# A change to a kernel

A Trainium2 kernel in Tile for eight cores. Each change is traced through the code before it is run; then its result is given, and at the end why.

## The inputs

From the reference program:

~~~python
kernel_name = 'mk_conv_seq_d2_conv_nchw96_r2_13c71b'
~~~

The reference program's inputs, by name, type and shape, before any split over the cores:

~~~text
x: bfloat16 [16, 48, 32, 32]
L0_conv_fc1_w: bfloat16 [48, 48]
L0_conv_fc1_b: bfloat16 [48]
L0_conv_fc1_s: bfloat16 [48]
L0_conv_fc1_t: bfloat16 [48]
L0_conv_ew: bfloat16 [96, 96]
L0_conv_eb: bfloat16 [96]
L0_conv_es: bfloat16 [96]
L0_conv_et: bfloat16 [96]
L0_conv_fc2_w: bfloat16 [48, 96]
L0_conv_fc2_b: bfloat16 [48]
L0_conv_fc2_s: bfloat16 [48]
L0_conv_fc2_t: bfloat16 [48]
L1_conv_w_f: bfloat16 [192, 96, 3, 3]
L1_conv_b_f: bfloat16 [192]
L1_conv_w_b: bfloat16 [192, 96, 3, 3]
L1_conv_b_b: bfloat16 [192]
L1_conv_w_proj: bfloat16 [48, 96]
L1_conv_gamma: bfloat16 [48]
L1_conv_beta: bfloat16 [48]
~~~

## The kernel

This version passes the check below.

~~~python
import numpy as np
from concourse import mybir
import concourse.bass as bass
F32 = mybir.dt.float32
BF = mybir.dt.bfloat16
U32 = mybir.dt.uint32
U16 = mybir.dt.uint16
AF = mybir.ActivationFunctionType
OP = mybir.AluOpType
AX = mybir.AxisListType
def input_shard_spec():
    return {"x": (("core_a", "core_b", "hbm"), None, None, None)}
def _consts():
    p = np.arange(128)
    eye = np.eye(128, dtype=np.float32)
    off = {}
    cols = []
    n = 0
    def put(name, a):
        nonlocal n
        off[name] = (n, n + a.shape[1])
        cols.append(a.astype(np.float32))
        n += a.shape[1]
    put("I", eye)
    put("IH", 0.5 * eye)
    put("IQ", 0.25 * eye)
    put("ONE", np.ones((128, 128)))
    i2 = (p[:, None] % 64 == np.arange(64)[None]).astype(np.float32)
    put("NEG", -64.0 * i2)
    put("I2", i2)
    put("BO", -0.5 * (p[:, None] // 64 == p[None] // 64))
    put("MK", np.repeat((p[:, None] % 8 == np.arange(8)[None]).astype(np.float32), 64, axis=1))
    sel = np.zeros((128, 8, 128), np.float32)
    for q in range(128):
        sel[q, (q % 64) // 8, (q // 64) * 64:(q // 64) * 64 + 64] = 1
    nA = n
    put("SEL", sel.reshape(128, 1024))
    r = np.zeros((128, 2, 128), np.float32)
    r[np.arange(48), 0, np.arange(48)] = 1
    r[np.arange(48), 1, 64 + np.arange(48)] = 1
    put("R", r.reshape(128, 256))
    cb = np.concatenate(cols, 1)
    import ml_dtypes
    cb = cb.astype(ml_dtypes.bfloat16)
    cmb = ((p[:, None] % 64 == p[None] % 64) & (p[:, None] % 64 < 48)) / 16.0
    cf = np.concatenate([eye, (p % 64)[:, None], cmb], 1).astype(np.float32)
    return cb, off, cf, nA
def kernel(tc, ins, outs):
    nc = tc.nc
    out = outs[0][:, :, :, :]
    pe, act, dve, pool, sp = nc.tensor, nc.scalar, nc.vector, nc.gpsimd, nc.sync
    ET = mybir.EngineType
    cbn, off, cfn, nA = _consts()
    cbd = nc.inline_tensor(cbn, "kcb")
    cfd = nc.inline_tensor(cfn, "kcf")
    idd = [nc.dram_tensor("idx_scratch%d" % i, (2, 4096), BF) for i in range(2)]
    ins = {k: v[tuple(slice(None) for _ in v.shape)] for k, v in ins.items()}
    x = ins["x"]
    with tc.tile_pool(name="c", bufs=1) as cp, tc.tile_pool(name="w", bufs=2) as wp, \
            tc.tile_pool(name="za", bufs=2, space=bass.MemoryType.PSUM) as zap, \
            tc.tile_pool(name="zb", bufs=2, space=bass.MemoryType.PSUM) as zbp, \
            tc.tile_pool(name="pw", bufs=1, space=bass.MemoryType.PSUM) as pw_pool, \
            tc.tile_pool(name="ps", bufs=3, space=bass.MemoryType.PSUM) as pp, \
            tc.manual_schedule(engines={ET.PE, ET.Activation, ET.DVE, ET.Pool, ET.SP}):
        def ps(name):
            return pp.tile([128, 512], F32, name=name, tag="w")
        def psa(name):
            return zap.tile([128, 512], F32, name=name, tag="za")
        def psb(name):
            return zbp.tile([128, 512], F32, name=name, tag="zb")
        act.preload_act_table_set("sqrt_and_others")
        x2 = cp.tile([96, 2, 32, 32], BF, name="x2")
        xs = x.rearrange("b c h w -> c b (h w)")
        sp.dma_start(out=x2[0:48].rearrange("c b h w -> c b (h w)"), in_=xs)
        act.dma_start(out=x2[48:96].rearrange("c b h w -> c b (h w)"), in_=xs)
        cb = cp.tile([128, cbn.shape[1]], BF, name="cb")
        fw = cp.tile([48, 48], BF, name="fw")
        cf = cp.tile([128, cfn.shape[1]], F32, name="cf")
        prm = {}
        late = []
        def pcol(name, key, rows, n):
            t_ = cp.tile([128, 1], BF, name="prm_" + name)
            prm[name] = t_
            if len(rows) == 2:
                dve.memset(t_[:], 0.0)
            for r0 in rows:
                sp.dma_start(out=t_[r0:r0 + n], in_=ins[key].unsqueeze(1))
        x1 = cp.tile([128, 32, 2, 34], BF, name="x1")
        hs = cp.tile([128, 32, 2, 34], BF, name="hs")
        WX = cp.tile([128, 3, 4, 128], BF, name="WX")
        WH = cp.tile([128, 3, 4, 128], BF, name="WH")
        BT = cp.tile([128, 2, 8, 128], BF, name="BT")
        WcT = cp.tile([98, 3, 128], BF, name="WcT")
        xw = cp.tile([98, 2, 8, 2, 64], BF, name="xw")
        F = cp.tile([96, 2, 128], BF, name="F")
        PJ = cp.tile([128, 2, 128], BF, name="PJ")
        xn = cp.tile([128, 2, 8, 48], F32, name="xn")
        ysb = cp.tile([128, 2, 16, 32], BF, name="ysb")
        xg = cp.tile([128, 2, 16, 32], BF, name="xg")
        dm = cp.tile([128, 512], BF, name="dm")
        wpj = cp.tile([48, 128], BF, name="wpj")
        snd = cp.tile([128, 2], F32, name="snd")
        mh = cp.tile([128, 1], F32, name="mh")
        dve.memset(dm[:], 0.0)
        dve.memset(WX[:], 0.0)
        dve.memset(WH[:], 0.0)
        sp.dma_start(out=fw[:], in_=ins["L0_conv_fc1_w"])
        pcol("fs", "L0_conv_fc1_s", (0,), 48)
        pcol("fb", "L0_conv_fc1_b", (0,), 48)
        pcol("ft", "L0_conv_fc1_t", (0,), 48)
        sp.dma_start(out=cb[:, 0:nA], in_=cbd[:, 0:nA])
        sp.dma_start(out=cf[:], in_=cfd[:])
        ewt = cp.tile([96, 96], BF, name="ewt")
        sp.dma_start(out=ewt[:], in_=ins["L0_conv_ew"])
        pcol("es", "L0_conv_es", (0,), 96)
        pcol("eb", "L0_conv_eb", (0,), 96)
        pcol("et", "L0_conv_et", (0,), 96)
        wraw = cp.tile([128, 4 * 864], BF, name="wraw")
        for d, k in enumerate(("L1_conv_w_f", "L1_conv_w_b")):
            src = ins[k].rearrange("(g o) i a b -> o g (i a b)", g=4)
            dst = wraw[:].rearrange("p (g f) -> p g f", g=4)
            sp.dma_start(out=dst[64 * d:64 * d + 48], in_=src)
        sp.dma_start(out=cb[:, nA:], in_=cbd[:, nA:])
        f2w = cp.tile([48, 96], BF, name="f2w")
        sp.dma_start(out=f2w[:], in_=ins["L0_conv_fc2_w"])
        pcol("s2", "L0_conv_fc2_s", (0, 64), 48)
        pcol("b2", "L0_conv_fc2_b", (0, 64), 48)
        pcol("t2", "L0_conv_fc2_t", (0, 64), 48)
        dve.memset(wpj[:], 0.0)
        sp.dma_start(out=wpj[:].rearrange("o (d c) -> o d c", d=2)[:, :, 0:48],
                     in_=ins["L1_conv_w_proj"].rearrange("o (d c) -> o d c", d=2))
        for d, k in enumerate(("L1_conv_b_f", "L1_conv_b_b")):
            bsrc = ins[k].rearrange("(u g o) -> u g o", u=1, g=4)
            sp.dma_start(out=WX[48:49, 1, :, 64 * d:64 * d + 48], in_=bsrc)
            sp.dma_start(out=WX[49:50, 1, 2, 64 * d:64 * d + 48], in_=bsrc[:, 2])
        pcol("ga", "L1_conv_gamma", (0, 64), 48)
        pcol("be", "L1_conv_beta", (0, 64), 48)
        def C(name, rows=slice(None)):
            a, b = off[name]
            return cb[rows, a:b]
        def P(name, n=128):
            return prm[name][0:n]
        I = C("I")
        IF = cf[:, 0:128]
        jcol = cf[:, 128:129]
        CMB = cf[:, 129:257]
        warm = pw_pool.tile([128, 512], F32, name="warm")
        def dummy(k=1, n=208):
            for _ in range(k):
                pe.matmul(warm[:, 0:n], lhsT=dm[:, 0:128], rhs=dm[:, 0:n], start=True, stop=True)
        whl = cp.tile([96, 3, 98], BF, name="whl")
        Cc = wp.tile([112, 64], F32, name="Cc")
        dve.memset(whl[:, 1, 96:98], 0.0)
        dve.memset(Cc[:], 0.0)
        dve.memset(snd[:], 0.0)
        dve.memset(mh[:], -0.5)
        pool.memset(xw[96:98].rearrange("p a b c d -> p (a b c d)").bitcast(U32), 0x3F803F80)
        pool.memset(WcT[:, :, 96:128], 0.0)
        pool.memset(BT[:, :, :, 96:128], 0.0)
        pool.memset(F[:].rearrange("p a b -> p (a b)").bitcast(U32), 0)
        pool.memset(x1[32:64].rearrange("p a b c -> p (a b c)").bitcast(U32), 0x3F003F00)
        pool.memset(PJ[:].rearrange("p a b -> p (a b)").bitcast(U32), 0)
        pool.memset(ysb[96:128].rearrange("p a b c -> p (a b c)").bitcast(U32), 0)
        def pads(t_):
            v_ = t_[:].rearrange("p s b w -> p (s b) w")
            pool.memset(v_[0:128, :, 0:34:33], 0.0)
        dummy(k=18)
        x2v = x2[:].rearrange("c b (wr r) (wc k) -> c b wr r wc k", wr=4, wc=4)
        WR = [(0, 3), (1, 2)]
        def xwcopy(hf, w, fn):
            for b in range(2):
                o_ = xw[0:96, hf, 4 * b:4 * b + 4, w, :].rearrange("p q (r k) -> p r q k", r=8)
                fn(o_, x2v[:, b, WR[hf][w]])
        xwcopy(0, 0, dve.tensor_copy)
        xwcopy(0, 1, act.copy)
        xwcopy(1, 0, pool.tensor_copy)
        xwcopy(1, 1, pool.tensor_copy)
        pads(x1)
        pads(hs)
        weffb = cp.tile([48, 49], F32, name="weffb")
        dve.tensor_scalar(weffb[:, 0:48], fw[:], P("fs", 48), None, OP.mult)
        dve.tensor_scalar(weffb[:, 48:49], P("fb", 48), P("fs", 48), P("ft", 48), OP.mult, OP.add)
        whm = cp.tile([48, 98], BF, name="whm")
        dve.tensor_copy(whm[:, 0:48], weffb[:, 0:48])
        dve.tensor_copy(whm[:, 96:97], weffb[:, 48:49])
        dve.tensor_tensor(whm[:, 48:96], weffb[:, 0:48], whm[:, 0:48], OP.subtract)
        dve.tensor_tensor(whm[:, 97:98], weffb[:, 48:49], whm[:, 96:97], OP.subtract)
        pw = ps("pw")
        pe.matmul(pw[0:98, 0:48], lhsT=whm[:], rhs=I[0:48, 0:48], start=True, stop=True)
        W1T = cp.tile([98, 48], BF, name="W1T")
        act.copy(W1T[:], pw[0:98, 0:48])
        def pair_ap(hf, p, k=98):
            return xw[0:k, hf, p].rearrange("p w n -> p (w n)")
        ss = cp.tile([128, 2, 8], F32, name="ss")
        mx = cp.tile([128, 2, 8], F32, name="mx")
        rn = cp.tile([128, 2, 8], F32, name="rn")
        sqv = cp.tile([128, 2, 8], F32, name="sqv")
        nods, sqs, Dqs, xnTs, Gs = [], [], [], [], [[], []]
        for hf in range(2):
            nd = ps("nd")
            ndv = nd[:, 0:384].rearrange("p (q c) -> p q c", q=8)
            for p in range(8):
                pe.matmul(ndv[:, p], lhsT=pair_ap(hf, p), rhs=W1T[:], start=(p == 0), stop=True, skip_group_check=True)
            sq = wp.tile([128, 384], F32, name="sq")
            act.activation(sq[:], nd[:, 0:384], AF.Square)
            nods.append(ndv)
            sqs.append(sq)
        def norms(hf):
            dve.tensor_reduce(ss[:, hf], sqs[hf][:].rearrange("p (q c) -> p q c", q=8), AX.X, OP.add)
            dve.tensor_scalar(mx[:, hf], ss[:, hf], 1e-24, None, OP.max)
            dve.tensor_scalar(sqv[:, hf], ss[:, hf], 1e24, 1.0, OP.mult, OP.min)
            act.activation(mx[:, hf], mx[:, hf], AF.Sqrt)
            Dq = wp.tile([128, 8, 64], BF, name="Dq")
            pool.tensor_tensor(Dq[:], C("I2").unsqueeze(1).to_broadcast([128, 8, 64]),
                               sqv[:, hf].unsqueeze(2).to_broadcast([128, 8, 64]), OP.mult)
            Dqs.append(Dq)
        def normalize(hf):
            dve.reciprocal(rn[:, hf], mx[:, hf])
            for j in range(2):
                q = slice(4 * j, 4 * j + 4)
                dve.tensor_tensor(xn[:, hf, q], nods[hf][:, q], rn[:, hf, q].unsqueeze(2).to_broadcast([128, 4, 48]), OP.mult)
        def transp(hf):
            xnT = [[wp.tile([128, 4, 64], F32, name="xnT%d%d" % (j, w)) for w in range(2)] for j in range(2)]
            for j in range(2):
                pts = [(psa, psb)[j]("pt") for w in range(2)]
                for p in range(4):
                    for w in range(2):
                        r = slice(64 * w, 64 * w + 64)
                        ptv = pts[w][:, 0:256].rearrange("p (q n) -> p q n", q=4)
                        pe.matmul(ptv[64 * w:64 * w + 48, p], lhsT=xn[r, hf, 4 * j + p, :], rhs=IF[r, r], start=True, stop=True)
                for w in range(2):
                    r = slice(64 * w, 64 * w + 48)
                    (act.copy if w == 0 or hf == 1 else dve.tensor_copy)(
                        xnT[j][w][r], pts[w][r, 0:256].rearrange("p (q n) -> p q n", q=4))
            xnTs.append(xnT)
        def gram_pre(hf, j):
            G = (ps, psb)[hf]("G")
            Gv = G[:, 0:256].rearrange("p (q m) -> p q m", q=4)
            pe.matmul(Gv, lhsT=I, rhs=C("NEG").unsqueeze(1).to_broadcast([128, 4, 64]), start=True, stop=False, skip_group_check=True)
            Gs[hf].append(Gv)
        def gram_dq(hf, j):
            pe.matmul(Gs[hf][j], lhsT=C("BO"), rhs=Dqs[hf][:, 4 * j:4 * j + 4], start=False, stop=False, skip_group_check=True)
        def gram(hf, j):
            for p in range(4):
                for w in range(2):
                    a = xnTs[hf][j][w][64 * w:64 * w + 48, p]
                    pe.matmul(Gs[hf][j][64 * w:64 * w + 64, p], lhsT=a, rhs=a, start=False, stop=True, skip_group_check=True)
        esb = cp.tile([96, 1], F32, name="esb")
        pe1 = ps("pe1")
        eT = cp.tile([48, 3, 96], F32, name="eT")
        wc = cp.tile([96, 3, 49], F32, name="wc")
        bA = cp.tile([96, 1], F32, name="bA")
        for j in range(2):
            pe.matmul(pe1[0:48, j * 96:j * 96 + 96], lhsT=ewt[:, 48 * j:48 * j + 48], rhs=I[0:96, 0:96], start=True, stop=True)
        dummy(k=3)
        norms(0)
        act.copy(eT[:, 2], pe1[0:48, 0:96])
        act.copy(eT[:, 1], pe1[0:48, 96:192])
        pool.tensor_tensor(eT[:, 0], eT[:, 2], eT[:, 1], OP.subtract)
        esf = cp.tile([96, 1], F32, name="esf")
        pool.tensor_copy(esf[:], P("es", 96))
        pool.tensor_scalar(esb[:], P("eb", 96), P("es", 96), P("et", 96), OP.mult, OP.add)
        normalize(0)
        norms(1)
        transp(0)
        pe2 = ps("pe2")
        for j in range(3):
            pe.matmul(pe2[0:96, 49 * j:49 * j + 49], lhsT=eT[:, j], rhs=weffb[:], start=True, stop=True)
        act.activation(wc[:].rearrange("p a b -> p (a b)"), pe2[0:96, 0:147], AF.Identity, scale=esf[:])
        act.preload_act_table_set("gelu_and_others")
        for j in range(2):
            gram_pre(0, j)
            gram_dq(0, j)
        normalize(1)
        for j in range(2):
            gram(0, j)
        pool.tensor_copy(whl[:, :, 0:48], wc[:, :, 0:48])
        pool.tensor_tensor(whl[:, :, 48:96], wc[:, :, 0:48], whl[:, :, 0:48], OP.subtract)
        pool.tensor_tensor(bA[:], wc[:, 2, 48:49], esb[:], OP.add)
        for j in (0, 2):
            pool.tensor_copy(whl[:, j, 96:97], bA[:])
            pool.tensor_tensor(whl[:, j, 97:98], bA[:], whl[:, j, 96:97], OP.subtract)
        ibs, v8s, i8s = [], [], []
        OH1 = cp.tile([128, 8, 512], BF, name="OH1")
        idxB = cp.tile([128, 2, 8, 512], BF, name="idxB")
        Ds = [None, None]
        idxTs = [None, None]
        for hf in range(2):
            v8s.append(cp.tile([128, 8, 8], F32, name="v8_%d" % hf))
            i8s.append(cp.tile([128, 8, 8], U32, name="i8_%d" % hf))
        def topk(hf, p, lag=1):
            if p < 8:
                dve.max(v8s[hf][:, p], Gs[hf][p // 4][:, p % 4])
            if p >= lag:
                dve.max_index(i8s[hf][:, p - lag], v8s[hf][:, p - lag], Gs[hf][(p - lag) // 4][:, (p - lag) % 4])
        def indices(hf):
            ib = wp.tile([128, 64], BF, name="ib")
            dve.tensor_copy(ib[:], i8s[hf][:].rearrange("p a b -> p (a b)"))
            pi = psa("pi")
            for w in range(2):
                r = slice(64 * w, 64 * w + 64)
                pe.matmul(pi[r, 0:64], lhsT=ib[r, :], rhs=I[r, r], start=True, stop=True)
            idxT = wp.tile([128, 64], BF, name="idxT")
            act.copy(idxT[:], pi[:, 0:64])
            sp.dma_start(out=idd[hf][:, :].rearrange("w (q n) -> (w q) n", n=64), in_=idxT[:])
            idxTs[hf] = idxT
        def idx_bcast(hf, p0, p1):
            for w in range(2):
                srcd = idd[hf][w:w + 1, 512 * p0:512 * p1].to_broadcast([64, 512 * (p1 - p0)])
                sp.dma_start(out=idxB[64 * w:64 * w + 64, hf, p0:p1].rearrange("p a b -> p (a b)"), in_=srcd)
        def make_D(hf):
            D = wp.tile([128, 8, 64], BF, name="D")
            dve.tensor_tensor(D[:], idxTs[hf][:].unsqueeze(1).to_broadcast([128, 8, 64]),
                              C("MK").rearrange("p (a b) -> p a b", a=8), OP.mult)
            Ds[hf] = D
        pf = [None]
        def fc2_weights():
            f2s = cp.tile([48, 96], BF, name="f2s")
            pool.tensor_scalar(f2s[:], f2w[:], P("s2", 48), None, OP.mult)
            pf = psa("pf")
            pe.matmul(pf[0:96, 0:48], lhsT=f2s[:], rhs=I[0:48, 0:48], start=True, stop=True)
            act.copy(F[:, 0, 0:48], pf[0:96, 0:48])
            act.copy(F[:, 1, 64:112], pf[0:96, 0:48])
        be2 = cp.tile([112, 1], F32, name="be2")
        def proj_weights():
            pj = ps("pj")
            pe.matmul(pj[:, 0:48], lhsT=wpj[:], rhs=C("IH")[0:48, 0:48], start=True, stop=True)
            act.copy(PJ[0:48, 0, 0:48], pj[0:48, 0:48])
            act.copy(PJ[64:112, 0, 64:112], pj[64:112, 0:48])
            act.copy(PJ[0:48, 1, 64:112], pj[0:48, 0:48])
            act.copy(PJ[64:112, 1, 0:48], pj[64:112, 0:48])
        def lstm_weights(xh, kw):
            Wd = (WX, WH)[xh]
            pl = psa("pl")
            for g in range(4):
                o0 = g * 864 + xh * 432
                sc = ("IH" if g != 2 else "I") if xh == 0 else ("IQ" if g != 2 else "IH")
                for d in range(2):
                    r = slice(64 * d, 64 * d + 48)
                    src = wraw[r, o0:o0 + 432].rearrange("p (i k) -> p i k", k=9)[:, :, 3 + kw]
                    pe.matmul(pl[r, g * 48:g * 48 + 48], lhsT=src, rhs=C(sc)[r, 64 * d:64 * d + 48], start=True, stop=True)
            plv = pl[:, 0:192].rearrange("p (g o) -> p g o", g=4)
            act.copy(Wd[0:48, kw, :, 0:48], plv[0:48])
            act.copy(Wd[64:112, kw, :, 64:112], plv[64:112])
        for p in range(10):
            topk(0, p, 2)
        pe3 = psa("pe3")
        for j in range(3):
            pe.matmul(pe3[0:98, 96 * j:96 * j + 96], lhsT=whl[:, j], rhs=I[0:96, 0:96], start=True, stop=True)
        act.copy(WcT[:, :, 0:96], pe3[0:98, 0:288].rearrange("p (a b) -> p a b", a=3))
        transp(1)
        def half_ops(hf, modes):
            ops = []
            st = {}
            def add(eng, cost, fn, *a):
                ops.append((eng, cost, fn, a))
            hm = wp.tile([96, 2, 8, 64], BF, name="hm")
            gs = wp.tile([96, 2, 512], BF, name="gs")
            bts = {}
            def bt_mm(q):
                pb = (psa, ps)[hf]("pbt")
                for p in range(4):
                    pe.matmul(pb[:, p * 96:p * 96 + 96], lhsT=pair_ap(hf, 4 * q + p, 96), rhs=WcT[0:96, 1, 0:96], start=True, stop=True)
                bts[q] = pb
            def bt_ev(q):
                act.copy(BT[:, hf, 4 * q:4 * q + 4, 0:96], bts[q][:, 0:384].rearrange("p (a b) -> p a b", a=4))
            def self_mm(w):
                pself = (psa, ps)[hf]("pself")
                pe.matmul(pself[:].rearrange("p (q n) -> p q n", q=8), lhsT=WcT[:, 2], rhs=xw[:, hf, :, w], start=True, stop=True)
                st["self", w] = pself
            def self_ev(w):
                act.activation(gs[:, w], st["self", w][0:96, :], AF.Gelu)
            def oh_mm(p):
                pb = psa("pbc")
                pe.matmul(pb[:], lhsT=C("SEL")[:, 128 * p:128 * p + 128], rhs=Ds[hf][:].rearrange("p a b -> p (a b)"), start=True, stop=True)
                st["pbc", p] = pb
            def oh_ev(p):
                if modes[p] == "P":
                    OH = wp.tile([128, 512], BF, name="OH", bufs=4)
                    dve.tensor_scalar(OH[:], st["pbc", p][:], jcol, None, OP.is_equal)
                elif modes[p] == "S":
                    OH = wp.tile([128, 512], BF, name="OH", bufs=4)
                    dve.tensor_scalar(OH[:], idxB[:, hf, p], jcol, None, OP.is_equal)
                else:
                    OH = OH1[:, p]
                    pool.tensor_scalar(OH, idxB[:, hf, p], jcol, None, OP.is_equal)
                st["OH", p] = OH
            def a_mm(p, w):
                if p < 8:
                    pg = ps("pg")
                    pe.matmul(pg[:].rearrange("p (k n) -> p k n", k=8), lhsT=WcT[:, 0],
                              rhs=xw[:, hf, p, w].unsqueeze(1).to_broadcast([98, 8, 64]),
                              start=True, stop=False, skip_group_check=True)
                    st["pg", p, w] = pg
            def g_mm(p, w):
                if p < 8:
                    r = slice(64 * w, 64 * w + 64)
                    pe.matmul(st["pg", p, w][:], lhsT=BT[r, hf, p], rhs=st["OH", p][r, :], start=False, stop=True, skip_group_check=True)
            def gelu(p, w):
                if p % 2 == 0 and w == 0:
                    st["gl", p // 2] = wp.tile([96, 2, 2, 512], BF, name="gl")
                act.activation(st["gl", p // 2][:, p % 2, w], st["pg", p, w][0:96, :], AF.Gelu)
            def tree(q, lvl):
                gl = st["gl", q][:].rearrange("p a b n -> p (a b) n")
                if lvl == 0:
                    t1 = st["t1"] = wp.tile([96, 4, 256], BF, name="t1")
                    dve.tensor_tensor(t1[:], gl[:, :, 0:256], gl[:, :, 256:512], OP.max)
                elif lvl == 1:
                    t1 = st["t1"]
                    t2 = st["t2"] = wp.tile([96, 4, 128], BF, name="t2")
                    dve.tensor_tensor(t2[:], t1[:, :, 0:128], t1[:, :, 128:256], OP.max)
                else:
                    t2 = st["t2"]
                    t3 = st["t2"][:].rearrange("p (a b) n -> p a b n", a=2)
                    dve.tensor_tensor(hm[:, :, 2 * q:2 * q + 2].rearrange("p w a n -> p a w n"),
                                      t3[:, :, :, 0:64], t3[:, :, :, 64:128], OP.max)
            def selfmax(w):
                dve.tensor_tensor(hm[:, w].rearrange("p q n -> p (q n)"), hm[:, w].rearrange("p q n -> p (q n)"), gs[:, w], OP.max)
            def fc2(sw):
                po = ps("po")
                for k in range(2):
                    w = k ^ sw
                    pe.matmul(po[:], lhsT=C("R")[0:48, 128 * k:128 * k + 128],
                              rhs=xw[0:48, hf, :, w], start=(k == 0), stop=False, skip_group_check=True)
                for k in range(2):
                    w = k ^ sw
                    pe.matmul(po[:], lhsT=F[:, k], rhs=hm[:, w].rearrange("p q n -> p (q n)"), start=False, stop=(k == 1), skip_group_check=True)
                st["po", sw] = po
            def fc2_ev(sw, k, b):
                wr = WR[hf][k ^ sw]
                rows = slice(64 * k, 64 * k + 48)
                src = st["po", sw][rows, 256 * b:256 * b + 256].rearrange("p (q r k) -> p r q k", q=4, r=8)
                if k == 0:
                    dst = x1[rows, 8 * wr:8 * wr + 8, b, 1:33]
                    dst = dst.rearrange("p r (q k) -> p r q k", q=4)
                    act.activation(dst, src, AF.Identity, bias=be2[rows])
                else:
                    s0 = 31 - 8 * wr
                    dst = x1[rows, s0 - 7:s0 + 1, b, 1:33][:, ::-1]
                    dst = dst.rearrange("p r (q k) -> p r q k", q=4)
                    dve.tensor_scalar(dst, src, be2[rows], None, OP.add)
            ev_cost = {0: 358, 1: 392}
            for q in range(2):
                add("pe", 0, bt_mm, q)
                add("act", 371, bt_ev, q)
            for w in range(2):
                add("pe", 0, self_mm, w)
                add("act", 478, self_ev, w)
            return locals()
        def run(ops):
            for eng, cost, fn, a in ops:
                fn(*a)
        H0 = half_ops(0, "PPPPSSSS")
        run(H0["ops"])
        H = H0
        indices(0)
        idx_bcast(0, 4, 8)
        make_D(0)
        dummy(k=3)
        for j in range(2):
            gram_pre(1, j)
            gram_dq(1, j)
        H["a_mm"](0, 0)
        for p in (0, 1):
            H["oh_mm"](p)
        H["a_mm"](0, 1)
        H["oh_ev"](0)
        H["oh_ev"](1)
        H["g_mm"](0, 0)
        H["g_mm"](0, 1)
        H["a_mm"](1, 0)
        for p in range(8):
            if p + 2 < 4:
                H["oh_mm"](p + 2)
            H["gelu"](p, 0)
            H["g_mm"](p + 1, 0)
            H["a_mm"](p + 1, 1)
            H["gelu"](p, 1)
            H["g_mm"](p + 1, 1)
            if p < 2:
                gram(1, p)
            dummy(k=2)
            if p + 2 < 8:
                H["oh_ev"](p + 2)
                H["a_mm"](p + 2, 0)
            if p >= 2:
                topk(1, p - 2)
            if 1 <= p < 7:
                lstm_weights((p - 1) // 3, (p - 1) % 3)
            if p == 7:
                fc2_weights()
            if p % 2 == 1:
                for l in range(3):
                    H["tree"](p // 2, l)
            if p == 6:
                dve.tensor_scalar(be2[:], P("b2", 112), P("s2", 112), P("t2", 112), OP.mult, OP.add)
        for p in range(6, 9):
            topk(1, p)
        for w in range(2):
            H["selfmax"](w)
        indices(1)
        idx_bcast(1, 0, 4)
        idx_bcast(1, 4, 8)
        H["fc2"](0)
        for b in range(2):
            for k in range(2):
                H["fc2_ev"](0, k, b)
        H1 = half_ops(1, "GGGGGGGG")
        q1 = list(H1["ops"])
        def add1(eng, cost, name, *a):
            q1.append((eng, cost, H1[name], a))
        for k in range(2):
            for b in range(2):
                q1.append((("act", "dve")[k], (358, 392)[k], H0["fc2_ev"], (1, k, b)))
        add1("pe", 0, "a_mm", 0, 0)
        add1("pe", 0, "a_mm", 0, 1)
        add1("pe", 0, "g_mm", 0, 0)
        add1("pe", 0, "g_mm", 0, 1)
        add1("pe", 0, "a_mm", 1, 0)
        for p in range(8):
            add1("act", 478, "gelu", p, 0)
            add1("pe", 0, "g_mm", p + 1, 0)
            add1("pe", 0, "a_mm", p + 1, 1)
            add1("act", 478, "gelu", p, 1)
            add1("pe", 0, "g_mm", p + 1, 1)
            add1("pe", 0, "a_mm", p + 2, 0)
            if p % 2 == 0 and p >= 2:
                for l in range(3):
                    add1("dve", (602, 335, 202)[l], "tree", p // 2 - 1, l)
        for l in range(3):
            add1("dve", (602, 335, 202)[l], "tree", 3, l)
        for w in range(2):
            add1("dve", 335, "selfmax", w)
        add1("pe", 0, "fc2", 0)
        for b in range(2):
            for k in range(2):
                add1(("act", "dve")[k], (358, 392)[k], "fc2_ev", 0, k, b)
        n8 = len(q1)
        add1("pe", 0, "fc2", 1)
        for b in range(2):
            for k in range(2):
                add1(("act", "dve")[k], (358, 392)[k], "fc2_ev", 1, k, b)
        H0["fc2"](1)
        for p in range(8):
            H1["oh_ev"](p)
        done = [0]
        def fill(ba, bd):
            a = d = 0
            while done[0] < len(q1):
                eng, cost, fn, ar = q1[done[0]]
                if eng == "act":
                    if a + cost > ba:
                        return
                    a += cost
                elif eng == "dve":
                    if d + cost > bd:
                        return
                    d += cost
                fn(*ar)
                done[0] += 1
        st6 = cp.tile([112, 4, 6], F32, name="st6")
        yp = None
        BW = "p (b w) -> p b w"
        GORD = "figo"
        GW = {"i": 0, "f": 1, "g": 2, "o": 3}
        za = {}
        zb = {}
        def xpart(u, part):
            if part == 0:
                za[u] = zap.tile([128, 2, 3, 64], F32, name="za", tag="za")
            elif u % 4 == 0:
                zb[u // 4] = zbp.tile([128, 8, 64], F32, name="zb", tag="zb")
            for gi in ((0, 1), (2, 3))[part]:
                if gi < 3:
                    o_ = za[u][:, :, gi]
                    st_ = gi == 0
                else:
                    o_ = zb[u // 4][:, 2 * (u % 4):2 * (u % 4) + 2]
                    st_ = u % 4 == 0
                for kw in (1, 0, 2):
                    pe.matmul(o_.rearrange("p s (b w) -> p s b w", b=2), lhsT=WX[0:112, kw, GW[GORD[gi]]],
                              rhs=x1[0:112, 2 * u:2 * u + 2, :, kw:kw + 32], start=(kw == 1 and st_), stop=False, skip_group_check=True)
        def proj(t):
            nonlocal yp
            s = t - 16
            if s % 4 == 0:
                yp = ps("yp")
            yv = yp[:, 64 * (s % 4):64 * (s % 4) + 64].rearrange("p (b w) -> p b w", b=2)
            pe.matmul(yv, lhsT=PJ[0:112, 0], rhs=hs[0:112, t, :, 1:33], start=True, stop=False, skip_group_check=True)
            pe.matmul(yv, lhsT=PJ[0:112, 1], rhs=hs[0:112, 31 - t, :, 1:33], start=False, stop=True, skip_group_check=True)
        def yevac(t):
            s = t - 16
            act.copy(ysb[0:112, :, s - 3:s + 1, :].rearrange("p b s w -> p s b w"),
                     yp[0:112, 0:256].rearrange("p (s b w) -> p s b w", s=4, b=2))
            dve.bn_stats(st6[:, s // 4], yp[0:112, 0:256])
        xpart(0, 0)
        xpart(0, 1)
        for t in range(32):
            if t == 8:
                while done[0] < n8:
                    fill(1e9, 1e9)
                xpart(4, 0)
                xpart(4, 1)
            z = za[t // 2][:, t % 2]
            zo = zb[t // 8][:, t % 8]
            if t > 0:
                for gi in range(4):
                    for kw in range(3):
                        pe.matmul((z[:, gi] if gi < 3 else zo).rearrange(BW, b=2), lhsT=WH[0:112, kw, GW[GORD[gi]]], rhs=hs[0:112, t - 1, :, kw:kw + 32],
                                  start=False, stop=(kw == 2), skip_group_check=True)
            u = t // 2 + 1
            if u < 16 and u != 4:
                xpart(u, t % 2)
            if t > 16:
                proj(t - 1)
            dummy(k=5 if t >= 8 else 3)
            fig = wp.tile([112, 3, 64], F32, name="fig")
            og = wp.tile([112, 64], F32, name="og")
            act.activation(fig[:], z[0:112], AF.Tanh)
            act.activation(og[:], zo[0:112], AF.Tanh)
            vv = wp.tile([112, 64], F32, name="vv")
            uu = wp.tile([112, 64], F32, name="uu")
            dve.scalar_tensor_tensor(vv[:], fig[:, 0], 1.0, Cc[:], OP.add, OP.mult)
            dve.scalar_tensor_tensor(uu[:], fig[:, 1], 1.0, fig[:, 2], OP.add, OP.mult)
            Cc = wp.tile([112, 64], F32, name="Cc")
            dve.scalar_tensor_tensor(Cc[:], vv[:], 0.5, uu[:], OP.mult, OP.add)
            fill(480, 400)
            th = wp.tile([112, 64], F32, name="th")
            act.activation(th[:], Cc[:], AF.Tanh, scale=0.5)
            dve.scalar_tensor_tensor(hs[0:112, t, :, 1:33], og[:].rearrange(BW, b=2), 1.0, th[:].rearrange(BW, b=2), OP.add, OP.mult)
            fill(760, 700)
            if t > 16 and t % 4 == 0:
                yevac(t - 1)
            if t == 2:
                proj_weights()
            if t == 12:
                pool.memset(xg[32:64].rearrange("p b s w -> p (b s w)").bitcast(U32), 0)
                pool.memset(xg[96:128].rearrange("p b s w -> p (b s w)").bitcast(U32), 0)
                for b in range(2):
                    pool.tensor_copy(xg[0:112, b], x1[0:112, 16:32, b, 1:33])
        proj(31)
        yevac(31)
        mv = cp.tile([112, 2], F32, name="mv")
        dve.bn_aggr(mv[:], st6[:])
        msq = cp.tile([112, 1], F32, name="msq")
        dve.tensor_tensor(msq[:], mv[:, 0:1], mv[:, 0:1], OP.mult)
        dve.tensor_copy(snd[0:112, 0:1], mv[:, 0:1])
        dve.tensor_tensor(snd[0:112, 1:2], mv[:, 1:2], msq[:], OP.add)
        ally = cp.tile([128, 8, 1024], BF, name="ally")
        allx = cp.tile([128, 8, 1024], BF, name="allx")
        alls = cp.tile([128, 8, 2], F32, name="alls")
        with tc.collective(replica_groups=[list(range(8))], shared_outs=[ally[:], allx[:], alls[:]], sems=3) as cc:
            inc0 = cc.remote_dma_broadcast_einops(allx[:], xg[:].rearrange("p b s w -> p (b s w)"), remote_sem=cc.sems[0], repeat="R p f -> S p R f")
            inc1 = cc.remote_dma_broadcast_einops(ally[:], ysb[:].rearrange("p b s w -> p (b s w)"), remote_sem=cc.sems[1], repeat="R p f -> S p R f")
            inc2 = cc.remote_dma_broadcast_einops(alls[:], snd[:], remote_sem=cc.sems[2], repeat="R p f -> S p R f")
            cc.wait_inc(cc.sems[0], 16, acquire=[allx[:]])
            cc.wait_inc(cc.sems[1], 16, acquire=[ally[:]])
            cc.wait_inc(cc.sems[2], 16, acquire=[alls[:]])
        ssum = cp.tile([128, 2], F32, name="ssum")
        dve.tensor_reduce(ssum[:], alls[:].rearrange("p r f -> p f r"), AX.X, OP.add)
        pst = ps("pst")
        pe.matmul(pst[:, 0:2], lhsT=CMB, rhs=ssum[:], start=True, stop=True)
        gst = cp.tile([128, 2], F32, name="gst")
        dve.tensor_copy(gst[:], pst[:, 0:2])
        va = cp.tile([128, 4], F32, name="va")
        dve.tensor_tensor(va[:, 0:1], gst[:, 0:1], gst[:, 0:1], OP.mult)
        dve.tensor_tensor(va[:, 1:2], gst[:, 1:2], va[:, 0:1], OP.subtract)
        dve.tensor_scalar(va[:, 1:2], va[:, 1:2], 1e-5, None, OP.add)
        pool.tensor_tensor(va[:, 2:3], va[:, 1:2], mh[:], OP.pow)
        sb = cp.tile([128, 2], F32, name="sb")
        dve.tensor_tensor(sb[:, 0:1], va[:, 2:3], P("ga"), OP.mult)
        dve.tensor_tensor(va[:, 3:4], sb[:, 0:1], gst[:, 0:1], OP.mult)
        dve.tensor_tensor(sb[:, 1:2], P("be"), va[:, 3:4], OP.subtract)
        ov = out.rearrange("(r b) c h w -> c r b (h w)", r=8)
        for r in range(8):
            yr = wp.tile([112, 1024], BF, name="yr")
            act.activation(yr[:], ally[0:112, r], AF.Relu, scale=sb[0:112, 0:1], bias=sb[0:112, 1:2])
            fr = wp.tile([112, 2, 16, 32], BF, name="fr")
            dve.tensor_tensor(fr[0:48].rearrange("p b s w -> p (b s w)"), yr[0:48], allx[0:48, r], OP.add)
            for b in range(2):
                a0 = yr[64:112, 512 * b:512 * b + 512].rearrange("p (s w) -> p s w", s=16)
                a1 = allx[64:112, r, 512 * b:512 * b + 512].rearrange("p (s w) -> p s w", s=16)
                dve.tensor_tensor(fr[64:112, b][:, ::-1], a0, a1, OP.add)
            sp.dma_start(out=ov[:, r, :, 512:1024], in_=fr[0:48].rearrange("p b s w -> p b (s w)"))
            sp.dma_start(out=ov[:, r, :, 0:512], in_=fr[64:112].rearrange("p b s w -> p b (s w)"))
~~~

## The check

Each version is built for the chip and then run in the instruction-level simulator with its race detector on. The run must end, and the outputs must be finite and agree with the reference within bounds. A version can fail by a data race, a semaphore race, a deadlock, NaN or inf, wrong values, a read of memory that it has not written, or a refusal by the build. The simulator fills memory that was never written with NaN and refuses most reads of bytes that still belong to an earlier tile. Tile gives a tile its slot at its first write; tiles of one tag take their slots in the order in which the code first writes them, while other ready work may be reordered; a deadlock over slots is found when the kernel is built.

## Change 1, to the kernel above

~~~diff
--- before.py
+++ after.py
@@ -164,7 +164,7 @@
         def pads(t_):
             v_ = t_[:].rearrange("p s b w -> p (s b) w")
             pool.memset(v_[0:128, :, 0:34:33], 0.0)
-        dummy(k=18)
+        dummy(k=22)
         x2v = x2[:].rearrange("c b (wr r) (wc k) -> c b wr r wc k", wr=4, wc=4)
         WR = [(0, 3), (1, 2)]
         def xwcopy(hf, w, fn):
@@ -252,7 +252,7 @@
         bA = cp.tile([96, 1], F32, name="bA")
         for j in range(2):
             pe.matmul(pe1[0:48, j * 96:j * 96 + 96], lhsT=ewt[:, 48 * j:48 * j + 48], rhs=I[0:96, 0:96], start=True, stop=True)
-        dummy(k=3)
+        dummy(k=12)
         norms(0)
         act.copy(eT[:, 2], pe1[0:48, 0:96])
         act.copy(eT[:, 1], pe1[0:48, 96:192])
@@ -272,8 +272,10 @@
             gram_pre(0, j)
             gram_dq(0, j)
         normalize(1)
+        dummy(k=3)
         for j in range(2):
             gram(0, j)
+            dummy(k=2)
         pool.tensor_copy(whl[:, :, 0:48], wc[:, :, 0:48])
         pool.tensor_tensor(whl[:, :, 48:96], wc[:, :, 0:48], whl[:, :, 0:48], OP.subtract)
         pool.tensor_tensor(bA[:], wc[:, 2, 48:49], esb[:], OP.add)
@@ -301,7 +303,7 @@
                 r = slice(64 * w, 64 * w + 64)
                 pe.matmul(pi[r, 0:64], lhsT=ib[r, :], rhs=I[r, r], start=True, stop=True)
             idxT = wp.tile([128, 64], BF, name="idxT")
-            act.copy(idxT[:], pi[:, 0:64])
+            (dve.tensor_copy if hf == 0 else act.copy)(idxT[:], pi[:, 0:64])
             sp.dma_start(out=idd[hf][:, :].rearrange("w (q n) -> (w q) n", n=64), in_=idxT[:])
             idxTs[hf] = idxT
         def idx_bcast(hf, p0, p1):
@@ -329,8 +331,9 @@
             act.copy(PJ[64:112, 0, 64:112], pj[64:112, 0:48])
             act.copy(PJ[0:48, 1, 64:112], pj[0:48, 0:48])
             act.copy(PJ[64:112, 1, 0:48], pj[64:112, 0:48])
-        def lstm_weights(xh, kw):
-            Wd = (WX, WH)[xh]
+        pls = {}
+        def lstm_mm(i):
+            xh, kw = divmod(i, 3)
             pl = psa("pl")
             for g in range(4):
                 o0 = g * 864 + xh * 432
@@ -339,16 +342,23 @@
                     r = slice(64 * d, 64 * d + 48)
                     src = wraw[r, o0:o0 + 432].rearrange("p (i k) -> p i k", k=9)[:, :, 3 + kw]
                     pe.matmul(pl[r, g * 48:g * 48 + 48], lhsT=src, rhs=C(sc)[r, 64 * d:64 * d + 48], start=True, stop=True)
-            plv = pl[:, 0:192].rearrange("p (g o) -> p g o", g=4)
+            pls[i] = pl
+        def lstm_ev(i):
+            xh, kw = divmod(i, 3)
+            Wd = (WX, WH)[xh]
+            plv = pls[i][:, 0:192].rearrange("p (g o) -> p g o", g=4)
             act.copy(Wd[0:48, kw, :, 0:48], plv[0:48])
             act.copy(Wd[64:112, kw, :, 64:112], plv[64:112])
+        lstm_mm(0)
+        lstm_mm(1)
+        lstm_ev(0)
+        lstm_ev(1)
         for p in range(10):
             topk(0, p, 2)
         pe3 = psa("pe3")
         for j in range(3):
             pe.matmul(pe3[0:98, 96 * j:96 * j + 96], lhsT=whl[:, j], rhs=I[0:96, 0:96], start=True, stop=True)
         act.copy(WcT[:, :, 0:96], pe3[0:98, 0:288].rearrange("p (a b) -> p a b", a=3))
-        transp(1)
         def half_ops(hf, modes):
             ops = []
             st = {}
@@ -365,7 +375,7 @@
             def bt_ev(q):
                 act.copy(BT[:, hf, 4 * q:4 * q + 4, 0:96], bts[q][:, 0:384].rearrange("p (a b) -> p a b", a=4))
             def self_mm(w):
-                pself = (psa, ps)[hf]("pself")
+                pself = (psb, ps)[hf]("pself")
                 pe.matmul(pself[:].rearrange("p (q n) -> p q n", q=8), lhsT=WcT[:, 2], rhs=xw[:, hf, :, w], start=True, stop=True)
                 st["self", w] = pself
             def self_ev(w):
@@ -400,36 +410,37 @@
                 if p % 2 == 0 and w == 0:
                     st["gl", p // 2] = wp.tile([96, 2, 2, 512], BF, name="gl")
                 act.activation(st["gl", p // 2][:, p % 2, w], st["pg", p, w][0:96, :], AF.Gelu)
-            def tree(q, lvl):
-                gl = st["gl", q][:].rearrange("p a b n -> p (a b) n")
+            def tree(p0, n, lvl):
+                gl = st["gl", p0 // 2][:, p0 % 2:p0 % 2 + n].rearrange("p a b n -> p (a b) n")
                 if lvl == 0:
-                    t1 = st["t1"] = wp.tile([96, 4, 256], BF, name="t1")
+                    t1 = st["t1"] = wp.tile([96, 2 * n, 256], BF, name="t1_%d" % n)
                     dve.tensor_tensor(t1[:], gl[:, :, 0:256], gl[:, :, 256:512], OP.max)
                 elif lvl == 1:
                     t1 = st["t1"]
-                    t2 = st["t2"] = wp.tile([96, 4, 128], BF, name="t2")
+                    t2 = st["t2"] = wp.tile([96, 2 * n, 128], BF, name="t2_%d" % n)
                     dve.tensor_tensor(t2[:], t1[:, :, 0:128], t1[:, :, 128:256], OP.max)
                 else:
-                    t2 = st["t2"]
-                    t3 = st["t2"][:].rearrange("p (a b) n -> p a b n", a=2)
-                    dve.tensor_tensor(hm[:, :, 2 * q:2 * q + 2].rearrange("p w a n -> p a w n"),
-                                      t3[:, :, :, 0:64], t3[:, :, :, 64:128], OP.max)
-            def selfmax(w):
-                dve.tensor_tensor(hm[:, w].rearrange("p q n -> p (q n)"), hm[:, w].rearrange("p q n -> p (q n)"), gs[:, w], OP.max)
-            def fc2(sw):
-                po = ps("po")
+                    hmv = hm[:, :, p0:p0 + n].rearrange("p w a n -> p a w n")
+                    if lvl == 2:
+                        t3 = st["t2"][:].rearrange("p (a b) n -> p a b n", a=n)
+                        dve.tensor_tensor(hmv, t3[:, :, :, 0:64], t3[:, :, :, 64:128], OP.max)
+                    else:
+                        dve.tensor_tensor(hm[:, :, p0:p0 + n], hm[:, :, p0:p0 + n],
+                                          gs[:].rearrange("p w (q n) -> p w q n", q=8)[:, :, p0:p0 + n], OP.max)
+            def fc2(sw, b):
+                qs = slice(4 * b, 4 * b + 4)
                 for k in range(2):
                     w = k ^ sw
-                    pe.matmul(po[:], lhsT=C("R")[0:48, 128 * k:128 * k + 128],
-                              rhs=xw[0:48, hf, :, w], start=(k == 0), stop=False, skip_group_check=True)
-                for k in range(2):
-                    w = k ^ sw
-                    pe.matmul(po[:], lhsT=F[:, k], rhs=hm[:, w].rearrange("p q n -> p (q n)"), start=False, stop=(k == 1), skip_group_check=True)
-                st["po", sw] = po
+                    if b == 0:
+                        st["po", sw, k] = (psa if hf == 0 and sw == 0 else ps)("po")
+                    o_ = st["po", sw, k][:, 256 * b:256 * b + 256].rearrange("p (q n) -> p q n", q=4)
+                    pe.matmul(o_, lhsT=C("R")[0:48, 128 * k:128 * k + 128],
+                              rhs=xw[0:48, hf, qs, w], start=(b == 0), stop=False, skip_group_check=True)
+                    pe.matmul(o_, lhsT=F[:, k], rhs=hm[:, w, qs], start=False, stop=True, skip_group_check=True)
             def fc2_ev(sw, k, b):
                 wr = WR[hf][k ^ sw]
                 rows = slice(64 * k, 64 * k + 48)
-                src = st["po", sw][rows, 256 * b:256 * b + 256].rearrange("p (q r k) -> p r q k", q=4, r=8)
+                src = st["po", sw, k][rows, 256 * b:256 * b + 256].rearrange("p (q r k) -> p r q k", q=4, r=8)
                 if k == 0:
                     dst = x1[rows, 8 * wr:8 * wr + 8, b, 1:33]
                     dst = dst.rearrange("p r (q k) -> p r q k", q=4)
@@ -451,19 +462,22 @@
             for eng, cost, fn, a in ops:
                 fn(*a)
         H0 = half_ops(0, "PPPPSSSS")
-        run(H0["ops"])
         H = H0
+        for q in range(2):
+            H["bt_mm"](q)
+            H["bt_ev"](q)
+        dummy(k=6)
+        for w in range(2):
+            H["self_mm"](w)
+            H["self_ev"](w)
         indices(0)
         idx_bcast(0, 4, 8)
         make_D(0)
-        dummy(k=3)
-        for j in range(2):
-            gram_pre(1, j)
-            gram_dq(1, j)
+        dummy(k=4)
         H["a_mm"](0, 0)
+        H["a_mm"](0, 1)
         for p in (0, 1):
             H["oh_mm"](p)
-        H["a_mm"](0, 1)
         H["oh_ev"](0)
         H["oh_ev"](1)
         H["g_mm"](0, 0)
@@ -475,45 +489,64 @@
             H["gelu"](p, 0)
             H["g_mm"](p + 1, 0)
             H["a_mm"](p + 1, 1)
+            if 2 <= p < 6:
+                lstm_ev(p)
             H["gelu"](p, 1)
             H["g_mm"](p + 1, 1)
-            if p < 2:
-                gram(1, p)
+            if 1 <= p < 5:
+                lstm_mm(p + 1)
+            if p == 0:
+                transp(1)
+            if p == 2:
+                for j in range(2):
+                    gram_pre(1, j)
+                    gram_dq(1, j)
+            if p in (3, 4):
+                gram(1, p - 3)
+            if p == 5:
+                fc2_weights()
             dummy(k=2)
             if p + 2 < 8:
                 H["oh_ev"](p + 2)
                 H["a_mm"](p + 2, 0)
-            if p >= 2:
-                topk(1, p - 2)
-            if 1 <= p < 7:
-                lstm_weights((p - 1) // 3, (p - 1) % 3)
-            if p == 7:
-                fc2_weights()
-            if p % 2 == 1:
-                for l in range(3):
-                    H["tree"](p // 2, l)
+            if p in (1, 3, 5):
+                for l in range(4):
+                    H["tree"](p - 1, 2, l)
+            if p == 3:
+                dve.tensor_scalar(be2[:], P("b2", 112), P("s2", 112), P("t2", 112), OP.mult, OP.add)
+            if p in (5, 6):
+                for k in range(2):
+                    topk(1, 2 * (p - 5) + k)
+            if p in (6, 7):
+                for l in range(4):
+                    H["tree"](p, 1, l)
             if p == 6:
-                dve.tensor_scalar(be2[:], P("b2", 112), P("s2", 112), P("t2", 112), OP.mult, OP.add)
-        for p in range(6, 9):
+                H["fc2"](0, 0)
+        for k in range(2):
+            H["fc2_ev"](0, k, 0)
+        H["fc2"](0, 1)
+        for k in range(2):
+            H["fc2_ev"](0, k, 1)
+        for p in range(4, 9):
             topk(1, p)
-        for w in range(2):
-            H["selfmax"](w)
         indices(1)
         idx_bcast(1, 0, 4)
         idx_bcast(1, 4, 8)
-        H["fc2"](0)
-        for b in range(2):
-            for k in range(2):
-                H["fc2_ev"](0, k, b)
-        H1 = half_ops(1, "GGGGGGGG")
+        H1 = half_ops(1, "SGSGSGSG")
         q1 = list(H1["ops"])
         def add1(eng, cost, name, *a):
             q1.append((eng, cost, H1[name], a))
+        q1.append(("pe", 0, H0["fc2"], (1, 0)))
+        q1.append(("pe", 0, H0["fc2"], (1, 1)))
         for k in range(2):
             for b in range(2):
                 q1.append((("act", "dve")[k], (358, 392)[k], H0["fc2_ev"], (1, k, b)))
+        for p in (1, 3, 5, 7):
+            q1.append(("pool", 0, H1["oh_ev"], (p,)))
+        add1("dve", 263, "oh_ev", 0)
         add1("pe", 0, "a_mm", 0, 0)
         add1("pe", 0, "a_mm", 0, 1)
+        add1("dve", 263, "oh_ev", 2)
         add1("pe", 0, "g_mm", 0, 0)
         add1("pe", 0, "g_mm", 0, 1)
         add1("pe", 0, "a_mm", 1, 0)
@@ -524,25 +557,26 @@
             add1("act", 478, "gelu", p, 1)
             add1("pe", 0, "g_mm", p + 1, 1)
             add1("pe", 0, "a_mm", p + 2, 0)
+            if p in (1, 3):
+                add1("dve", 263, "oh_ev", p + 3)
             if p % 2 == 0 and p >= 2:
-                for l in range(3):
-                    add1("dve", (602, 335, 202)[l], "tree", p // 2 - 1, l)
-        for l in range(3):
-            add1("dve", (602, 335, 202)[l], "tree", 3, l)
-        for w in range(2):
-            add1("dve", 335, "selfmax", w)
-        add1("pe", 0, "fc2", 0)
-        for b in range(2):
-            for k in range(2):
-                add1(("act", "dve")[k], (358, 392)[k], "fc2_ev", 0, k, b)
+                for l in range(4):
+                    add1("dve", (602, 335, 202, 202)[l], "tree", p - 2, 2, l)
+            if p == 6:
+                add1("pe", 0, "fc2", 0, 0)
+        for l in range(4):
+            add1("dve", (602, 335, 202, 202)[l], "tree", 6, 2, l)
+        for k in range(2):
+            add1(("act", "dve")[k], (358, 392)[k], "fc2_ev", 0, k, 0)
+        add1("pe", 0, "fc2", 0, 1)
+        for k in range(2):
+            add1(("act", "dve")[k], (358, 392)[k], "fc2_ev", 0, k, 1)
         n8 = len(q1)
-        add1("pe", 0, "fc2", 1)
+        add1("pe", 0, "fc2", 1, 0)
+        add1("pe", 0, "fc2", 1, 1)
         for b in range(2):
             for k in range(2):
                 add1(("act", "dve")[k], (358, 392)[k], "fc2_ev", 1, k, b)
-        H0["fc2"](1)
-        for p in range(8):
-            H1["oh_ev"](p)
         done = [0]
         def fill(ba, bd):
             a = d = 0
~~~

### Trace

1. The hunks in order.
 - `dummy(k=22)`, `dummy(k=12)`, and the extra dummies near `gram(0, j)`: PE writes to `warm`, pool `pw`.
 - `indices`: for hf 0 the `pi` to `idxT` copy moves from ACT to DVE.
 - `lstm_weights` splits into `lstm_mm(i)`/`lstm_ev(i)` through `pls`. Items 0 and 1 run before `topk(0, …)`. PSUM tag `za`.
 - `transp(1)` moves into the p loop at p=0. `self_mm` for hf 0 moves to `psb`.
 - `tree(p0, n, lvl)` takes level 3, which replaces `selfmax`. New tags are `t1_1`, `t1_2`, `t2_1`, `t2_2`.
 - `fc2(sw, b)`: one PSUM tile per k, two column halves. hf 0 with sw 0 uses `psa`, the rest use `ps`.
 - H0 loop: `gram_pre(1)` at p=2, `gram(1)` at p=3 and 4, `fc2_weights` at 5, `fc2(0, 0)` at 6, `topk(1)` from 5.
 - H1: modes "SGSGSGSG". `oh_ev` and H0's `fc2(1, ·)` enter q1.

2. Dummies: `warm` has its own bank, and nothing reads it. `dm` was set by `dve.memset(dm[:], 0.0)`. Closed.

3. `dve.tensor_copy(idxT[:], pi[:, 0:64])` has one PSUM input and a bf16 SBUF output, which the PSUM page of the Trainium skill allows VectorE to do. The indices 0..63 are exact in bf16. Closed.

4. LSTM weights. Which trips hold a pair? mm 0, 1 then ev 0, 1 come early. In the loop, `1 <= p < 5` gives mm 2..5 at p=1..4, and `2 <= p < 6` gives ev 2..5 at p=2..5. Every ev follows its mm by one trip. The writes are `Wd[0:48…]` and `Wd[64:112…]`, and the bias DMAs use rows 48 and 49, so the two are disjoint. All six finish before `xpart(0, 0)`. At the early pair, tag `za` (2 slots) holds only the evacuated `pt` tiles of `transp(0)`. Closed.

5. Tag `za`, H0 start. `pe3`, the two `pbt` and `pi` are each read before the next need. Then `oh_mm(0)` and `oh_mm(1)` take both slots, and `oh_ev(0)`, `oh_ev(1)` release them. At p=0 `oh_mm(2)` takes one. `transp(1)` then writes `pts[0]` in the other, and `pts[1]` before `pts[0]` is complete. Does `pts[1]` ever get a slot? It needs pbc(2) released by `oh_ev(2)`, which the code writes after `transp(1)`.

6. Following that wait: `oh_ev(2)` is a DVE instruction reading pbc(2), already written by PE. `transp(1)` puts no work on DVE, because `hf == 1` selects `act.copy`. The earlier DVE work (`topk(0)`, `make_D`, `oh_ev(0)`, `oh_ev(1)`) needs only earlier PE results. Its `OH` tile is the third of four slots. So PE waits for DVE, while DVE waits for nothing behind PE's blocked instruction. There is no cycle.

7. Rest of `za`.
 - p=1: pbc(3) and `pl` 2 share the two slots; the `pt` tiles were copied at p=0.
 - p=2: `lstm_ev(2)` precedes `lstm_mm(3)`. p=5: `pf` is copied to `F`.
 - p=6: the two `po` tiles take both slots. No other `za` write comes until `indices(1)`, which follows the last `fc2_ev(0, k, 1)`. Closed.

8. Tag `zb`: two `pself`, evacuated; then two `pt` at p=0; then G1 at p=2. G1 lives until `topk(1, 8)`, and `zb[0]` in `xpart(0, 1)` is later. `gram(1, 0)` and `gram(1, 1)` at p=3 and 4 precede `topk(1, 0)` at p=5. The top-k trips are 0, 1 (p=5), 2, 3 (p=6) and 4..8, so all eight `max` and all eight `max_index` run.

9. `fc2` values. For b=0, `start=(b == 0)` clears the bank's bits on all four quadrants (128 output columns of `R`), and F then adds. For b=1 the columns 256:512 have clear bits, so `R` with start=False overwrites and F adds. The PSUM page states that the clear covers the whole 2 KiB bank. Tile k holds w = k^sw in rows 64k..64k+47, exactly what `fc2_ev` reads. Shapes: out [128,4,64], `hm[:, w, qs]` [96,4,64], `xw[0:48, hf, qs, w]` [48,4,64]. The evacuation of half 0 and PE's write of half 1 share a bank, and Tile orders same-bank pairs within a tensor.

10. Is `hm` ready? `fc2(0, 0)` at p=6 reads q 0..3: `tree(0, 2, ·)` at p=1 and `tree(2, 2, ·)` at p=3 wrote them, level 3 included. `F` came at p=5, `be2` at p=3. `fc2(0, 1)` follows `tree(4, 2)`, `tree(6, 1)` and `tree(7, 1)`. For n=1, `gl[:, 0:1]` gives [96,2,512], t1 is [96,2,256], and t3 and `hmv` match at [96,1,2,64]. The maximum with `gs` covers all eight q. Closed. The new tags add 3 KiB; the large tiles come to roughly 165 KiB of 208.

11. H1 one-hot order: the pool items 1, 3, 5, 7 come first. DVE 0 and 2 precede `g_mm(0, 0)`; 4 comes at p=1 before g(4) at p=3; 6 comes at p=3 before g(6) at p=5. `st["OH", p]` is always set. `idxB` for hf 1 is filled by both `idx_bcast(1, …)` calls.

12. Tag `w` in q1 is the dangerous part: a blocked PE write ahead of recurrence matmuls could stall ACT before the releasing gelu. The fill trips are:
 - t0: bt_ev; bt_ev. t1: self_ev; self_ev, then H0 `fc2(1, 0)` and `fc2(1, 1)` (2 slots held).
 - t2: 358; then 358 and 392. k=0 is released, so `proj_weights` finds a slot.
 - t3: 392 and the pool items, stop at 263; then both oh_ev, a00, a01, g00, g01, a10, gelu00, g10, a11.
 - t4: gelu01, a20; gelu10, a21. t5: gelu11, a30, oh4; gelu20, a31.
 - t6: gelu21, a40, stop at 602; then 602. t7: 335; then 202, 202, gelu30, a41.
 Each a_mm finds the slot its preceding gelu released.

13. At t=8 `fill(1e9, 1e9)` drains all of q1 in one run. In it `fc2(0, 0)` at p=6 needs two slots while pg(7,0) and pg(7,1) live. One is free; the second waits for `gelu(7, 0)`. That gelu depends on g(7,0), already ahead on PE, and no recurrence activation lies between. So there is no cycle. The later `fc2(1, 0)` follows the evacuations of sw 0.

14. `gl` has two slots: in H1 p=4 needs tree(0) (p=2), and p=6 needs tree(2) (p=4). Both are earlier. x1 rows 0..7 are written before the loop, rows 8..31 by the t=8 drain, ahead of `xpart(4, 0)`. Closed.

15. Weighing: no value, race or unwritten read was found. The riskiest accesses are the two slot waits on releases written later, at `pts[1]` of `transp(1)` and the second `po` of H1. The first is closed by `H["oh_ev"](p + 2)` on a DVE queue free of transpose work, the second by the single drain at t=8. The forecast is a pass, with a slot deadlock as the remaining risk.

Verdict before the run: it passes the check (chance of passing: 82 in 100).

### Result

The version passed the check.

## Why change 1 passed

A near version deadlocked:

~~~text
concourse.bass_interp.DeadlockException: Deadlock detected!
Tile po_854 (needed by I-855, InstMatmult from kernel.py::437) is waiting for a slot of tag 'za' of pool 'za' (bufs=2); all of that tag's slots are held by po_851, za_776.
If the tiles on a line above must be live at the same time, raise bufs= for their tag or give some of them another tag.
Core 0, ins I-856, InstMatmult from kernel.py::439 deadlocked waiting for instruction I-855, InstMatmult from kernel.py::437 to start in instruction I-856
Core 0, ins I-857, InstMatmult from kernel.py::437 deadlocked waiting for instruction I-856, InstMatmult from kernel.py::439 to start in instruction I-857
[cut]
~~~

From that version to this one:

~~~diff
--- before.py
+++ after.py
@@ -433,5 +433,5 @@
                     w = k ^ sw
                     if b == 0:
-                        st["po", sw, k] = st["popool", k]("po")
+                        st["po", sw, k] = (psa if hf == 0 and sw == 0 else ps)("po")
                     o_ = st["po", sw, k][:, 256 * b:256 * b + 256].rearrange("p (q n) -> p q n", q=4)
                     pe.matmul(o_, lhsT=C("R")[0:48, 128 * k:128 * k + 128],
@@ -451,6 +451,4 @@
                     dst = dst.rearrange("p r (q k) -> p r q k", q=4)
                     dve.tensor_scalar(dst, src, be2[rows], None, OP.add)
-            st["popool", 0] = psa if hf == 0 else ps
-            st["popool", 1] = psa if hf == 0 else ps
             ev_cost = {0: 358, 1: 392}
             for q in range(2):
~~~

The easiest place to break is the pair of `po` tiles that H0's `fc2(1, 0)` opens from q1, inside the recurrence. The line that keeps it right is `(psa if hf == 0 and sw == 0 else ps)("po")`: that pair goes to tag `w`. By hand, `fill` reaches it in the second call of t=1. The H1 `pself` readers precede it in q1, so two of the three slots serve it, and `fc2_ev(1, …)` releases them at t=2 and t=3.

In the near version `st["popool", k]` is `psa` for hf 0 whatever `sw` is. `zap` has `bufs=2` and shares tag `za` with the LSTM gate tiles. The message shows the result: `po_854` waits while `po_851` and `za_776` hold both slots. By the order of first writes, `po_851` took the slot of `za[0]`, free after t=1, and `za_776` is `za[1]`, first written at t=0. Its last reader is the `fig` activation of t=3, which needs recurrence matmuls behind I-855 on PE; the message prints I-856 waiting for I-855 to start. `po_851` is not released either: `fc2_ev(1, 0, 1)` reads its second half, which `fc2(1, 1)` writes behind I-855.

The sw=0 pair may stay in `psa`: it is written and evacuated before `xpart(0, 0)`.

The deciding rule, a tag's slots all held by tiles whose release lies behind the blocked write, comes from the message and the code.

On a chip. No chip run of this version is shown, and a pass in the simulator leaves that open.

The trace in hindsight. Step 12 decided it: it puts H0's `fc2(1, 0)` at t=1 in tag `w` "(2 slots held)", the placement the near version lacks; its fill trips recount correctly. It never asks what the same pair would do in `za`, and step 15 ranks two other slot waits as riskiest. Step 12, "Each a_mm finds the slot its preceding gelu released", is false for three: a00, a01 and a10 precede every H1 gelu and use slots last held by `po` or `pj` tiles. The result settles the doubts on `pts[1]` of `transp(1)` and on the second `po` of H1: neither deadlocks in the build.

To carry over. When deferred work that opens PSUM tiles is queued into a recurrence, check at the trip where it runs which tiles of its tag are live, and whether their last readers need matmuls issued behind it on PE.
